# A change to a kernel

A Trainium2 kernel in raw Bass. Each change is traced through the code before it is run; then its result is given, and at the end why.

## The inputs

From the reference program:

~~~python
kernel_name = 'mk_seq_postln_d1_jaxref_r4_c9e7ab'
_drawn_inputs = setup_inputs
def setup_inputs(seed: int=0):
    np.random.seed(seed)
    _w = jnp.asarray
    def _L0_attn_setup():
        import jax, jax.numpy as jnp
        import numpy as np
        B, T, D_MODEL, D_STATE = (8, 512, 256, 64)
        key = jax.random.key(seed)
        ks = jax.random.split(key, 11)
        def lecun(k, shape):
            fan_in = shape[0]
            return jax.random.normal(k, shape, jnp.float32) / jnp.sqrt(jnp.float32(fan_in))
        return {'x': jax.random.normal(ks[0], (B, T, D_MODEL), jnp.float32), 'W_in': lecun(ks[1], (D_MODEL, D_STATE)), 'b_in': jnp.zeros((D_STATE,), jnp.float32), 'W_gate': lecun(ks[2], (D_MODEL, D_MODEL)), 'b_gate': jnp.zeros((D_MODEL,), jnp.float32), 'A': lecun(ks[3], (D_STATE, D_STATE)), 'Bm': lecun(ks[4], (D_STATE, D_STATE)), 'C': lecun(ks[5], (D_MODEL, D_STATE)), 'D': lecun(ks[6], (D_MODEL, D_STATE)), 'W_out': lecun(ks[7], (D_MODEL, D_MODEL)), 'b_out': jnp.zeros((D_MODEL,), jnp.float32)}
    _L0_attn_in = _L0_attn_setup()
    def _L0_ffn_setup():
        import jax, jax.numpy as jnp
        import numpy as np
        def _binarize(w):
            alpha = jax.lax.stop_gradient(jnp.mean(jnp.abs(w), axis=1, keepdims=True))
            bw = alpha * jnp.sign(w)
            return w + jax.lax.stop_gradient(bw - w)
        key = jax.random.key(seed)
        k1, k2, k3, k4, k5 = jax.random.split(key, 5)
        D, H = (256, 1024)
        x = jax.random.normal(k1, (64, 196, D), dtype=jnp.float32)
        w1 = jax.random.normal(k2, (H, D), dtype=jnp.float32) * 0.02
        b1 = jax.random.normal(k3, (H,), dtype=jnp.float32) * 0.02
        w2 = jax.random.normal(k4, (D, H), dtype=jnp.float32) * 0.02
        b2 = jax.random.normal(k5, (D,), dtype=jnp.float32) * 0.02
        return {'x': x, 'w1': w1, 'b1': b1, 'w2': w2, 'b2': b2}
    _L0_ffn_in = _L0_ffn_setup()
    _d = {'L0_attn_x': _L0_attn_in['x'], 'L0_attn_W_in': _L0_attn_in['W_in'], 'L0_attn_b_in': _L0_attn_in['b_in'], 'L0_attn_W_gate': _L0_attn_in['W_gate'], 'L0_attn_b_gate': _L0_attn_in['b_gate'], 'L0_attn_A': _L0_attn_in['A'], 'L0_attn_Bm': _L0_attn_in['Bm'], 'L0_attn_C': _L0_attn_in['C'], 'L0_attn_D': _L0_attn_in['D'], 'L0_attn_W_out': _L0_attn_in['W_out'], 'L0_attn_b_out': _L0_attn_in['b_out'], 'L0_ffn_w1': _L0_ffn_in['w1'], 'L0_ffn_b1': _L0_ffn_in['b1'], 'L0_ffn_w2': _L0_ffn_in['w2'], 'L0_ffn_b2': _L0_ffn_in['b2']}
    _x0 = _d['L0_attn_x']
    _d['L0_attn_x'] = jax.random.normal(jax.random.fold_in(jax.random.key(seed), 1), (2, 4096, 256), dtype=_x0.dtype)
    del _x0
    return _d
def setup_inputs(seed=0):
    import zlib
    import numpy as np
    out = dict(_drawn_inputs(seed))
    spreads = {'L0_attn_b_in': (0.0, 0.52), 'L0_attn_b_gate': (0.0, 0.727), 'L0_attn_b_out': (0.0, 0.1)}
    factors = {'L0_ffn_b1': 8.0, 'L0_ffn_b2': 2.923}
    for name, (base, spread) in spreads.items():
        noise = np.random.default_rng([zlib.crc32(name.encode()), seed]).standard_normal(out[name].shape)
        drawn = base * np.exp(spread * noise) if base else spread * noise
        out[name] = jnp.asarray(drawn.astype(out[name].dtype))
    for name, factor in factors.items():
        out[name] = (out[name] * factor).astype(out[name].dtype)
    return out
~~~

## The kernel

This version passes the check below. Parts that the changes do not touch are left out, as marked.

~~~python
from contextlib import ExitStack
import concourse.bass as bass
from concourse import mybir
F32 = mybir.dt.float32
F16 = mybir.dt.float16
F32R = mybir.dt.float32r
I32 = mybir.dt.int32
ALU = mybir.AluOpType
ACT = mybir.ActivationFunctionType
AX = mybir.AxisListType
P = 128
STEPS = 4
RING = 3
WARM = 40
LN_EPS = 1e-5
# ... lines 16 to 19 left out
def gated_rnn_ffn(nc, x, W_in, b_in, W_gate, b_gate, A, Bm, C, D, W_out, b_out, w1, b1, w2, b2, out):
    BATCH, T, DM = x.shape
    NS = A.shape[0]
    H = w1.shape[0]
    KD = DM // P
    HC = H // P
    CHUNKS = P // BATCH
    L = T // CHUNKS
    NB = L // STEPS
    N = STEPS * P
    T0 = L - WARM
    B0 = T0 // STEPS
    LATE = 5
    GATED = NB - LATE
# ... lines 34 to 38 left out
    out_rows = out.rearrange("b (c s) d -> (b c) s d", s=L)
    with ExitStack() as ctx:
        def sb(name, shape, dt=F32):
            return ctx.enter_context(nc.sbuf_tensor(name, shape, dt))
        def sem(name):
            return ctx.enter_context(nc.semaphore(name))
        xT = sb("xT", [P, NB, KD, N])
        gT = sb("gT", [P, NB, KD, N])
        hu = sb("hu", [P, L + 1, P])
        with nc.sbuf_tensor("w_in", [P, KD, P], F32) as w_in:
            pass
        cd_lo = sb("cd_lo", [P, DM], F32R)
# ... lines 51 to 54 left out
        cd_hi = sb("cd_hi", [P, DM], F32R)
        w1s = sb("w1s", [P, KD, H], F16)
# ... lines 57 to 59 left out
        b1_col = sb("b1_col", [P, HC])
        alpha1 = sb("alpha1", [P, HC])
        alpha2 = sb("alpha2", [P, KD])
        alpha2_row = sb("alpha2_row", [P, DM])
        half_b_out = sb("half_b_out", [P, DM])
        b2_row = sb("b2_row", [P, DM])
        ident = sb("ident", [P, P])
# ... lines 67 to 83 stand in the diff
                nc.sbuf_tensor("w_gate_lo", [P, KD, DM], F32R) as w_gate_lo:
            pass
# ... lines 86 to 92 stand in the diff
        s_wrec = sem("recurrence_weights_in")
# ... lines 94 to 134 left out
        s_hulo = sem("hu_lo_ready")
        s_ymm = sem("y_product")
        s_t = sem("gated_y_ready")
        s_ys = sem("ys_ready")
        s_yhi = sem("ys_hi_ready")
        s_ylo = sem("ys_lo_ready")
        s_wsplit = sem("w_out_parts_ready")
# ... lines 142 to 152 stand in the diff
        s_xlo = sem("x1_lo_ready")
        s_x1b = sem("residual_ready")
        s_f1 = sem("hidden_product")
        s_gelu = sem("gelu_ready")
# ... lines 157 to 169 stand in the diff
            "p b (h s k r) -> p b h s k r", h=2, s=STEPS, k=KD)
        STAGED = 4
        w1_stage = gT[:, NB - 2:NB].rearrange("p b k n -> p (b k n)").rearrange("p (j d) -> p j d", d=DM)
        w2_stage = gT[:, NB - STAGED:NB - 2].rearrange("p b k n -> p (b k n)").rearrange("p (k h) -> p k h", k=KD)
# ... lines 174 to 190 left out
        hid_scale = small[:, 13:14]
# ... lines 192 to 198 stand in the diff
            eng.wait_ge(s_const, 3)
        block = ctx.enter_context(nc.Block())
        @block.sync
        def _(sp):
            for s in range(STEPS):
                sp.dma_start(xrow_buf(0)[:, s, :], x_rows[:, T0 + s, :]).then_inc(s_x0[s], 16)
            for o in range(1, RING):
                sp.dma_start(xrow_buf(o), x_rows[:, T0 + o * STEPS:T0 + (o + 1) * STEPS, :]).then_inc(s_xin[o], 16)
# ... lines 207 to 211 left out
            for o in range(NB - B0 - 1, NB):
                block_o = (B0 + o) % NB
                sp.wait_ge(s_xt, (o - RING + 1) * STEPS)
                sp.dma_start(xrow_buf(o % RING), x_rows[:, block_o * STEPS:(block_o + 1) * STEPS, :]
                             ).then_inc(s_xin[o % RING], 16)
            sp.dma_start(w1_stage, w1.rearrange("(p j) d -> p j d", j=HC)).then_inc(s_w12, 16)
            sp.dma_start(w2_stage, w2.rearrange("(k p) h -> p k h", p=P)).then_inc(s_w12, 16)
# ... lines 219 to 238 stand in the diff
            pool.memset(ident[:, :], 0.0).then_inc(s_ident, 1)
# ... lines 240 to 245 stand in the diff
                               pattern=[[-1, P]], channel_multiplier=1).then_inc(s_const, 1)
# ... lines 247 to 251 left out
            pool.dma_start(b1_col[:, :], b1.rearrange("(p j) -> p j", j=HC)).then_inc(s_wc, 16)
# ... lines 253 to 264 left out
            def hu_low(n, half):
                apart(pool)
                pool.wait_ge(s_huhi, n * 2 + (half + 1 - 2 * WHOLE_Y))
                pool.tensor_tensor(hu_lo[HALVES[half], :, :], beside(n, half), hu_hi[HALVES[half], :, :].bitcast(F32),
                                   ALU.subtract).then_inc(s_hulo, 1)
            def mix(n):
                for m in range(KD):
# ... lines 272 to 351 stand in the diff
            act.dma_start(b_in_col[NS:P, :], b_in.rearrange("(s a) -> s a", a=1)).then_inc(s_bin, 16)
# ... lines 353 to 364 left out
            def gate(j, m):
                act.wait_ge(s_gmm, j * KD + m + 1)
                nc.scalar.activation(gT[:, j, m, :], bank[m][:, :], ACT.Sigmoid,
                                     bias=b_gate_col[:, m:m + 1]).then_inc(s_g, 1)
# ... lines 369 to 397 left out
            def ys_high(n, m, first=False):
                act.wait_ge(s_ys, n * KD + m + 1)
                if m == 0 and not first:
                    act.wait_ge(s_omm, n * 2)
                nc.scalar.activation(ys_hi[:, m, :], gT[:, n, m, :], ACT.Copy).then_inc(s_yhi, 1)
            def x1_hi(n, pair):
                act.wait_ge(s_x1t, n * 2 + pair + 1)
# ... lines 405 to 435 stand in the diff
                if n == GATED + 2:
                    for m in range(KD):
                        ys_high(0, m, first=True)
            for pair in range(2):
                x1_hi(0, pair)
            nc.scalar.activation(small[0:1, 29:30], ident[0:1, 0:1], ACT.Gelu)
# ... lines 442 to 453 stand in the diff
                for k in range(KD):
                    done = nc.tensor.transpose(bank[s][:, k * P:(k + 1) * P],
                                               xrow_buf(slot)[:, s, k * P:(k + 1) * P], ident[:, :])
                done.then_inc(s_xt, 1)
            def u_part(o, j, half, k):
                if k == 0:
                    pe.wait_ge(s_xtr, o * STEPS + 2 * half + 2)
                done = nc.tensor.matmul(bank[4 + half][:, 0:N // 2], w_in[:, k, :],
# ... lines 462 to 621 left out
            with pe.If(differ):
                with pe.Fori(0, CHUNKS) as r:
                    with pe.Fori(0, L // 2) as j:
                        for s in range(2):
                            pe.wait_ge(s_rh, r * (L + 1) + j * 2 + s + 1)
                            scan_step(j * 2 + s, s, s_rscan)
            def whole_y_products(n):
                pe.wait_ge(s_shift, n * STEPS + STEPS)
                for m in range(KD):
                    if n > 0:
                        pe.wait_ge(s_t, n * KD - KD + m + 1)
# ... lines 633 to 648 stand in the diff
                    pe.wait_ge(s_xlo, n * 2 - 1 + pair)
                for e in range(2):
                    tile = 2 * pair + e
                    rows = slice(tile * P, (tile + 1) * P)
                    parts = [(ys, w, k) for k in range(KD)
                             for ys, w in ((ys_hi[:, k, rows], w_out_hi), (ys_hi[:, k, rows], w_out_lo),
                                           (ys_lo[:, k, rows], w_out_hi))]
                    for i, (ys, w, k) in enumerate(parts):
                        done = nc.tensor.matmul(bank[6 + pair][:, e * DM:(e + 1) * DM], ys, w[:, k, :],
                                                start=(i == 0), stop=(i == len(parts) - 1))
                done.then_inc(s_omm, 1)
            def x1_transposes(n, pair):
                pe.wait_ge(s_x1, n * 2 + pair + 1)
                for e in range(2):
                    for k in range(KD):
                        at = (e * KD + k) * P
                        done = nc.tensor.transpose(bank[6 + pair][:, at:at + P],
# ... lines 666 to 678 stand in the diff
            def ffn_out(n, c, first=False):
# ... lines 680 to 686 stand in the diff
                                                w2s[:, c, :], start=(c == 0 and part == 0 and tile % 2 == 0),
                                                stop=(c == HC - 1 and part == 1 and tile % 2 == 1))
                done.then_inc(s_f2, 1)
# ... lines 690 to 707 stand in the diff
            gate_block(GATED + 2, gate_product)
            gate_block(GATED + 3, gate_product)
            for pair in range(2):
                out_products(0, pair, first=True)
            whole_y_products(1)
# ... lines 713 to 719 stand in the diff
            with pe.Fori(1, NB - 2) as i:
                iteration(i, True, True)
            iteration(NB - 2, False, True)
# ... lines 723 to 725 left out
        def _(dve):
# ... lines 727 to 810 left out
            def keep_x(j):
                dve.wait_ge(s_g, j * KD + KD)
                nc.vector.scalar_tensor_tensor(
                    out=xT[:, j].rearrange("p k n -> p (k n)"), in0=gT[:, j].rearrange("p k n -> p (k n)"),
                    scalar=-1.0, in1=xT[:, j].rearrange("p k n -> p (k n)"), op0=ALU.add,
                    op1=ALU.mult)
# ... lines 817 to 868 left out
            with dve.If(differ):
                nc.vector.tensor_copy(guess, end_state).then_inc(s_rh, 1)
                with dve.Fori(1, CHUNKS) as r:
                    dve.wait_ge(s_rh, r * (L + 1))
                    nc.vector.tensor_copy(guess, end_state).then_inc(s_rh, 1)
                dve.wait_ge(s_rh, CHUNKS * (L + 1))
            nc.vector.tensor_copy(small[:, 31:32], inv_scale).then_inc(s_done, 1)
# ... lines 876 to 922 stand in the diff
                    out=x1T[:, n, 1, 2 * pair:2 * pair + 2].rearrange("p s k r -> p (s k r)"),
                    in0=bank[6 + pair][:, :], scalar=X_SCALE,
                    in1=x1T[:, n, 0, 2 * pair:2 * pair + 2].rearrange("p s k r -> p (s k r)"),
# ... lines 926 to 1021 stand in the diff
                        dve.wait_ge(s_shift, step)
                    nc.vector.tensor_copy(hu[0:NS, step, :], hu[0:NS, step + 1, :]).then_inc(s_shift, 1)
# ... lines 1024 to 1086 stand in the diff
    import numpy as _np
# ... lines 1088 to 1097 left out
    args.append(nc.dram_tensor("out_rows", shape, _mybir.dt.float32, kind="ExternalOutput").ap())
# ... lines 1099 to 1101 left out
~~~

## The check

Each version is built for the chip and then run in the instruction-level simulator with its race detector on. The run must end, and the outputs must be finite and agree with the reference within bounds. A version can fail by a data race, a semaphore race, a deadlock, NaN or inf, wrong values, a read of memory that it has not written, or a refusal by the build. The simulator fills memory that was never written with NaN and refuses most reads of bytes that still belong to an earlier tile. The race detector takes semaphore waits and drains, with what follows from them, as order. Queue order serves between TensorE's matmuls and transposes, except in the row-tile case below; on another engine it does not order a compute instruction's write after an earlier compute instruction's read, whatever the distance. It also counts as data races, when nothing orders them, two engines on one PSUM bank and 32-partition quadrant, reads included; two matmuls from different row tiles of one tiling mode into one bank and quadrant; and two Pool instructions in which different Q7 cores both read or both write the same 16 partitions, the cores being counted from each operand's start partition. A wait on an engine's compute instruction covers its earlier compute instructions. Most reads of SBUF or PSUM bytes last written under another tensor's name are refused, padding included.

## Change 1, to the kernel above

~~~diff
--- before.py
+++ after.py
@@ -67,17 +67,15 @@
         ident16 = sb("ident16", [P, P], F16)
         small = sb("small", [P, 32])
         neg_half = sb("neg_half", [P, STEPS])
+        neg_one = sb("neg_one", [P, STEPS])
+        eps = sb("eps", [P, STEPS])
         flag_i = sb("flag_i", [1, 1], I32)
         with nc.sbuf_tensor("xg_hi", [P, 2, KD, N], F32R) as xg_hi, nc.sbuf_tensor("xg_lo", [P, 2, KD, N], F32R) as xg_lo:
             pass
-        g32 = sb("g32", [P, 2, N])
-        with nc.sbuf_tensor("fin", [P, STEPS, DM], F32) as fin:
-            pass
+        x_load = sb("x_load", [P, STEPS, DM])
         hu_hi = sb("hu_hi", [P, STEPS, P], F32R)
         hu_lo = sb("hu_lo", [P, STEPS, P], F32R)
         ys_hi = sb("ys_hi", [P, KD, N], F32R)
-        with nc.sbuf_tensor("x_load", [P, STEPS, DM], F32) as x_load:
-            pass
         ys_lo = sb("ys_lo", [P, KD, N], F32R)
         x1_rows = sb("x1_rows", [P, STEPS, DM])
         with nc.sbuf_tensor("w_gate_hi", [P, KD, DM], F32R) as w_gate_hi, \
@@ -86,7 +84,9 @@
         hid = sb("hid", [P, 3, 2, N], F16)
         stats = sb("stats", [P, 2, STEPS, 6])
         moments = sb("moments", [P, 2, STEPS, 2])
-        rstd = sb("rstd", [P, 2, STEPS])
+        rstd1 = sb("rstd1", [P, STEPS])
+        rstd2 = sb("rstd2", [P, NB, STEPS])
+        shift2 = sb("shift2", [P, NB, STEPS])
         bank = [ctx.enter_context(nc.psum_tensor(f"bank{i}", [P, N], F32)) for i in range(8)]
         s_win = sem("w_in_in")
         s_bin = sem("b_in_in")
@@ -142,11 +142,15 @@
         s_omm = sem("out_product")
         s_xl = sem("x_reloaded")
         s_xb = sem("x_plus_bias_ready")
-        s_ln = sem("norm_chain")
-        s_v1 = sem("first_variance_ready")
+        s_sum1 = sem("first_sum_ready")
+        s_sp1 = sem("first_spread_ready")
+        s_v1 = sem("first_moments_ready")
+        s_e1 = sem("first_variance_with_eps")
         s_rs1 = sem("first_rstd_ready")
-        s_v2 = sem("second_variance_ready")
-        s_rs2 = sem("second_rstd_ready")
+        s_sp2 = sem("second_spread_ready")
+        s_v2 = sem("second_moments_ready")
+        s_e2 = sem("second_norm_steps")
+        s_rs2 = sem("second_scale_and_shift_ready")
         s_x1 = sem("x1_ready")
         s_x1t = sem("x1_transposed")
         s_xhi = sem("x1_hi_ready")
@@ -157,13 +161,16 @@
         s_hhi = sem("hidden_hi_ready")
         s_hlo = sem("hidden_lo_ready")
         s_f2 = sem("ffn_product")
-        s_fin = sem("ffn_sum_ready")
+        s_scaled = sem("ffn_scaled")
         s_r2 = sem("ffn_residual_ready")
         s_or = sem("out_ready")
+        s_or_last = sem("last_out_ready")
         s_st = sem("out_stored")
         cd_t = hid[:, 2].rearrange("p a n -> p (a n)").bitcast(F32)[:, 0:DM]
         def xrow_buf(slot):
             return gT[:, slot].rearrange("p k n -> p (k n)").rearrange("p (s d) -> p s d", d=DM)
+        def pair_of(which):
+            return bank[which][:, :].rearrange("p (e d) -> p e d", d=DM)
         def rows_of(buf, n):
             return buf[:, n].rearrange("p k n -> p (k n)").rearrange("p (s d) -> p s d", d=DM)
         x1T = xT[:, :, :, :].rearrange("p b k n -> p b (k n)").bitcast(F16).rearrange(
@@ -192,7 +199,9 @@
         bound_pow = small[:, 14:15]
         abs_b1 = small[:, 16:16 + HC]
         HALVES = (slice(0, NS), slice(NS, P))
-        WHOLE_Y = 3
+        WHOLE_Y = 2
+        HIDDEN_BANKS = (3, 4, 5)
+        Y_BANK = 2
         def beside(n, half):
             return hu[HALVES[half], bass.ds(n * STEPS + (1 - half), STEPS), :]
         def apart(eng):
@@ -219,20 +228,21 @@
             sp.wait_ge(s_gmm, (GATED + 1) * KD)
             sp.dma_start(x_load[:, :, :], x_rows[:, 0:STEPS, :]).then_inc(s_xl, 16)
             for n in range(1, 4):
-                sp.wait_ge(s_omm, n * 2)
+                sp.wait_ge(s_sum1, n * 2)
                 sp.dma_start(x_load[:, :, :], x_rows[:, n * STEPS:(n + 1) * STEPS, :]).then_inc(s_xl, 16)
             with sp.Fori(0, NB - 4) as i:
                 sp.wait_ge(s_or, i + 1)
                 sp.dma_start(out_rows[:, bass.ds(i * STEPS, STEPS), :], rows_of(gT, i)).then_inc(s_st, 16)
-                sp.wait_ge(s_omm, i * 2 + 8)
+                sp.wait_ge(s_sum1, i * 2 + 8)
                 sp.dma_start(x_load[:, :, :], x_rows[:, bass.ds((i + 4) * STEPS, STEPS), :]).then_inc(s_xl, 16)
             for n in range(NB - 4, NB - 1):
                 sp.wait_ge(s_or, n + 1)
                 sp.dma_start(out_rows[:, n * STEPS:(n + 1) * STEPS, :], rows_of(gT, n)).then_inc(s_st, 16)
-            for done, pair in enumerate((1, 0)):
-                sp.wait_ge(s_or, NB + done)
-                at = L - STEPS + 2 * pair
-                sp.dma_start(out_rows[:, at:at + 2, :], rows_of(gT, NB - 1)[:, 2 * pair:2 * pair + 2, :]).then_inc(s_st, 16)
+            at = L - STEPS
+            sp.wait_ge(s_or_last, 1)
+            sp.dma_start(out_rows[:, at + 2:at + 4, :], rows_of(gT, NB - 1)[:, 2:4, :]).then_inc(s_st, 16)
+            sp.wait_ge(s_or, NB)
+            sp.dma_start(out_rows[:, at:at + 2, :], rows_of(gT, NB - 1)[:, 0:2, :]).then_inc(s_st, 16)
             sp.wait_ge(s_st, 16 * (NB + 1))
         @block.gpsimd
         def _(pool):
@@ -240,6 +250,8 @@
             pool.memset(hu[0:NS, 0, :], 0.0).then_inc(s_h0, 1)
             pool.memset(hu[0:NS, T0, :], 0.0).then_inc(s_h, 1)
             pool.memset(w_in[:, :, 0:NS], 0.0).then_inc(s_h0, 1)
+            pool.memset(neg_one[:, :], -1.0).then_inc(s_e2, 1)
+            pool.memset(eps[:, :], LN_EPS).then_inc(s_e2, 1)
             pool.memset(neg_half[:, :], -0.5).then_inc(s_const, 1)
             pool.wait_ge(s_ident, 1)
             pool.affine_select(out=ident[:, :], in_=ident[:, :], compare_op=ALU.not_equal, fill=1.0, base=0,
@@ -272,80 +284,90 @@
                     apart(pool)
                     pool.wait_ge(s_t, n * KD + m + 1)
                     pool.tensor_tensor(gT[:, n, m, :], gT[:, n, m, :], xT[:, n, m, :], ALU.subtract).then_inc(s_ys, 1)
+            def ys_low(n, m):
+                apart(pool)
+                pool.wait_ge(s_yhi, n * KD + m + 1)
+                pool.tensor_tensor(ys_lo[:, m, :], gT[:, n, m, :], ys_hi[:, m, :].bitcast(F32),
+                                   ALU.subtract).then_inc(s_ylo, 1)
             def add_bias(n):
                 apart(pool)
                 pool.wait_ge(s_xl, n * 16 + 16)
-                pool.tensor_tensor(x1_rows[:, :, :], x_load[:, :, :],
+                pool.tensor_tensor(x_load[:, :, :], x_load[:, :, :],
                                    half_b_out[:, None, :].broadcast_to([P, STEPS, DM]), ALU.add).then_inc(s_xb, 1)
             def residual(n):
                 apart(pool)
                 pool.wait_ge(s_x1, n * 2 + 2)
                 pool.tensor_tensor(rows_of(gT, n), x1_rows[:, :, :],
                                    b2_row[:, None, :].broadcast_to([P, STEPS, DM]), ALU.add).then_inc(s_x1b, 1)
-            def second_sum(n):
-                apart(pool)
-                pool.wait_ge(s_fin, n * 2 + 2)
-                pool.wait_ge(s_x1b, n + 1)
-                pool.tensor_tensor(rows_of(gT, n), fin[:, :, :], rows_of(gT, n), ALU.add).then_inc(s_r2, 1)
             def first_rstd(n, pair):
+                tiles = slice(2 * pair, 2 * pair + 2)
                 apart(pool)
                 pool.wait_ge(s_v1, n * 2 + pair + 1)
-                pool.tensor_tensor(rstd[:, 0, 2 * pair:2 * pair + 2], rstd[:, 0, 2 * pair:2 * pair + 2],
-                                   neg_half[:, 0:2], ALU.pow).then_inc(s_rs1, 1)
-            def second_rstd(n):
+                pool.tensor_tensor(rstd1[:, tiles], moments[:, 0, tiles, 1], eps[:, tiles], ALU.add).then_inc(s_e1, 1)
                 apart(pool)
-                pool.wait_ge(s_v2, n + 1)
-                pool.tensor_tensor(rstd[:, 1, :], rstd[:, 1, :], neg_half[:, :], ALU.pow).then_inc(s_rs2, 1)
-            def iteration(n, stage_y, stage_a, final, split_next=False):
+                pool.wait_ge(s_e1, n * 2 + pair + 1)
+                pool.tensor_tensor(rstd1[:, tiles], rstd1[:, tiles], neg_half[:, tiles], ALU.pow).then_inc(s_rs1, 1)
+            def second_rstd(n, tiles, moments_done, steps_done):
+                apart(pool)
+                pool.wait_ge(s_v2, moments_done)
+                pool.tensor_tensor(rstd2[:, n, tiles], moments[:, 1, tiles, 1], eps[:, tiles], ALU.add)
+                pool.tensor_tensor(shift2[:, n, tiles], moments[:, 1, tiles, 0], neg_one[:, tiles],
+                                   ALU.mult).then_inc(s_e2, 1)
+                apart(pool)
+                pool.wait_ge(s_e2, steps_done + 1)
+                pool.tensor_tensor(rstd2[:, n, tiles], rstd2[:, n, tiles], neg_half[:, tiles], ALU.pow).then_inc(s_e2, 1)
+                apart(pool)
+                pool.wait_ge(s_e2, steps_done + 2)
+                pool.tensor_tensor(shift2[:, n, tiles], shift2[:, n, tiles], rstd2[:, n, tiles],
+                                   ALU.mult).then_inc(s_rs2, 1)
+            ALL_TILES = slice(0, STEPS)
+            def iteration(n, stage_y, stage_a, final):
                 if stage_y:
-                    mix(n + 2)
-                if final:
-                    second_sum(n - 1)
-                if split_next:
-                    hu_low(n + 3, 0)
-                if stage_a:
-                    first_rstd(n + 1, 0)
-                if split_next:
                     apart(pool)
-                    pool.wait_ge(s_rs1, n * 2 + 3)
-                    hu_low(n + 3, 1)
+                    pool.wait_ge(s_xb, n + 2)
+                    hu_low(n + 2, 0)
+                    apart(pool)
+                    pool.wait_ge(s_hulo, n * 2 + 1)
+                    hu_low(n + 2, 1)
                     apart(pool)
                     pool.wait_ge(s_hulo, n * 2 + 2)
                 if stage_a:
-                    first_rstd(n + 1, 1)
+                    for pair in range(2):
+                        first_rstd(n + 1, pair)
+                if final:
+                    second_rstd(n - 1, ALL_TILES, n, n * 2)
+                if stage_y:
+                    mix(n + 2)
+                if stage_a:
                     residual(n + 1)
-                if final:
-                    second_rstd(n - 1)
                 if stage_y:
-                    apart(pool)
-                    pool.wait_ge(s_x1t, n * 2 + 4)
-                    pool.wait_ge(s_x1b, n + 2)
+                    for m in range(KD):
+                        ys_low(n + 2, m)
                     add_bias(n + 2)
             pool.wait_ge(s_const, 3)
             pool.wait_ge(s_done, 1)
             pool.wait_ge(s_hb, 1)
             add_bias(0)
             mix(0)
+            for m in range(KD):
+                ys_low(0, m)
             for pair in range(2):
                 first_rstd(0, pair)
             mix(1)
-            pool.wait_ge(s_x1t, 2)
-            pool.wait_ge(s_x1b, 1)
+            residual(0)
             add_bias(1)
-            iteration(0, True, True, False, split_next=True)
-            with pool.Fori(1, NB - 3) as i:
-                iteration(i, True, True, True, split_next=True)
-            iteration(NB - 3, True, True, True)
+            apart(pool)
+            pool.wait_ge(s_omm, 2)
+            for m in range(KD):
+                ys_low(1, m)
+            pool.wait_ge(s_ylo, 2 * KD)
+            iteration(0, True, True, False)
+            with pool.Fori(1, NB - 2) as i:
+                iteration(i, True, True, True)
             iteration(NB - 2, False, True, True)
             iteration(NB - 1, False, False, True)
-            pool.wait_ge(s_fin, NB * 2 - 1)
-            pool.wait_ge(s_x1b, NB)
-            last = rows_of(gT, NB - 1)
-            pool.tensor_tensor(last[:, 0:2, :], fin[:, 0:2, :], last[:, 0:2, :], ALU.add).then_inc(s_r2, 1)
-            for done, pair in enumerate((1, 0)):
-                tiles = slice(2 * pair, 2 * pair + 2)
-                pool.wait_ge(s_v2, NB + done)
-                pool.tensor_tensor(rstd[:, 1, tiles], rstd[:, 1, tiles], neg_half[:, 0:2], ALU.pow).then_inc(s_rs2, 1)
+            second_rstd(NB - 1, slice(0, 2), NB, NB * 2)
+            second_rstd(NB - 1, slice(2, 4), NB + 1, NB * 2 + 2)
         @block.scalar
         def _(act):
             act.dma_start(w_in[:, :, NS:P], W_in.rearrange("(k p) s -> p k s", p=P)).then_inc(s_win, 16)
@@ -405,31 +427,43 @@
                 nc.scalar.activation(
                     x1T[:, n, 0, 2 * pair:2 * pair + 2].rearrange("p s k r -> p (s k r)"),
                     bank[6 + pair][:, :], ACT.Copy, scale=X_SCALE).then_inc(s_xhi, 1)
-            def hu_high(n, half, first):
-                if half == 0 and not first:
-                    act.wait_ge(s_r2, n - 3)
+            def hu_high(n, half):
+                if half == 0:
+                    act.wait_ge(s_ymm, n * KD)
                 nc.scalar.activation(hu_hi[HALVES[half], :, :], beside(n, half), ACT.Copy).then_inc(s_huhi, 1)
-            def iteration(n, stage_y, stage_a, split_next=False, first=False):
+            def hidden_gelu(n, c):
+                which = HIDDEN_BANKS[c % 3]
+                act.wait_ge(s_f1, n * HC + c + 1)
+                nc.scalar.activation(bank[which][:, :], bank[which][:, :], ACT.Gelu, bias=b1_col[:, c:c + 1],
+                                     scale=alpha1[:, c:c + 1]).then_inc(s_gelu, 1)
+            def hidden_hi(n, c, first=False):
+                act.wait_ge(s_gelu, n * HC + c + 1)
+                if not (first and c < 3):
+                    act.wait_ge(s_f2, n * HC + c - 2 if c >= 3 else n * HC + (-1, 0, -2)[c])
+                nc.scalar.activation(hid[:, c % 3, 0, :], bank[HIDDEN_BANKS[c % 3]][:, :], ACT.Copy,
+                                     scale=hid_scale[:, 0:1]).then_inc(s_hhi, 1)
+            def second_norm(n, tiles):
+                for t in tiles:
+                    done = nc.scalar.activation(rows_of(gT, n)[:, t, :], rows_of(gT, n)[:, t, :], ACT.Identity,
+                                                bias=shift2[:, n, t:t + 1], scale=rstd2[:, n, t:t + 1])
+                return done
+            def iteration(n, stage_y, stage_a, store, first=False):
                 for c in range(HC):
-                    act.wait_ge(s_f1, n * HC + c + 1)
-                    if not (first and c < 2):
-                        act.wait_ge(s_hlo, n * HC + c - 1)
-                    nc.scalar.activation(g32[:, c % 2, :], bank[4 + c % 2][:, :], ACT.Gelu, bias=b1_col[:, c:c + 1],
-                                         scale=alpha1[:, c:c + 1]).then_inc(s_gelu, 1)
-                    act.wait_ge(s_gelu, n * HC + c + 1)
-                    if not (first and c < 3):
-                        act.wait_ge(s_f2, n * HC + c - 2 if c >= 3 else n * HC + (-1, 0, 0)[c])
-                    nc.scalar.activation(hid[:, c % 3, 0, :], g32[:, c % 2, :], ACT.Copy,
-                                         scale=hid_scale[:, 0:1]).then_inc(s_hhi, 1)
-                    if split_next and c in (2, 3):
-                        if c == 2 and not first:
-                            act.wait_ge(s_ymm, n * KD + 3 * KD)
-                        hu_high(n + 3, c - 2, first)
-                    if stage_a and c in (5, 6):
-                        x1_hi(n + 1, c - 5)
-                if stage_y:
-                    for m in range(KD):
-                        ys_high(n + 2, m)
+                    if stage_a and c == 6:
+                        x1_hi(n + 1, 0)
+                    hidden_gelu(n, c)
+                    hidden_hi(n, c, first)
+                    if stage_y and c < 2:
+                        hu_high(n + 2, c)
+                    if store and c == 2:
+                        act.wait_ge(s_rs2, n - 1)
+                        second_norm(n - 2, (0, 1))
+                    if store and c == 3:
+                        second_norm(n - 2, (2, 3)).then_inc(s_or, 1)
+                    if stage_a and c == 6:
+                        x1_hi(n + 1, 1)
+                    if stage_y and c in (6, 7):
+                        ys_high(n + 2, c - 6)
             for n in range(GATED + 2, NB):
                 for m in range(KD):
                     gate(n, m)
@@ -442,12 +476,16 @@
             for m in range(KD):
                 ys_high(1, m)
             act.wait_ge(s_scale, 1)
-            iteration(0, True, True, split_next=True, first=True)
-            with act.Fori(1, NB - 3) as i:
-                iteration(i, True, True, split_next=True)
-            iteration(NB - 3, True, True)
-            iteration(NB - 2, False, True)
-            iteration(NB - 1, False, False)
+            iteration(0, True, True, False, first=True)
+            iteration(1, True, True, False)
+            with act.Fori(2, NB - 2) as i:
+                iteration(i, True, True, True)
+            iteration(NB - 2, False, True, True)
+            iteration(NB - 1, False, False, True)
+            act.wait_ge(s_rs2, NB - 1)
+            second_norm(NB - 2, (0, 1, 2, 3)).then_inc(s_or, 1)
+            act.wait_ge(s_rs2, NB)
+            second_norm(NB - 1, (0, 1)).then_inc(s_or, 1)
         @block.tensor
         def _(pe):
             def transpose_step(o, s, slot):
@@ -633,16 +671,15 @@
                     nc.tensor.matmul(bank[2 + m][:, :], cd_t[:, m * P:(m + 1) * P],
                                      hu[:, bass.ds(n * STEPS, STEPS), :].rearrange("p s r -> p (s r)"),
                                      start=True, stop=True).then_inc(s_ymm, 1)
-            def y_products(n):
+            def y_products(n, m):
                 pe.wait_ge(s_hulo, n * 2 + (2 - 2 * WHOLE_Y))
-                for m in range(KD):
-                    pe.wait_ge(s_t, n * KD - KD + m + 1)
-                    cols = slice(m * P, (m + 1) * P)
-                    parts = ((cd_hi, hu_hi), (cd_lo, hu_hi), (cd_hi, hu_lo))
-                    for i, (w, rows) in enumerate(parts):
-                        done = nc.tensor.matmul(bank[2 + m][:, :], w[:, cols], rows[:, :, :].rearrange("p s r -> p (s r)"),
-                                                start=(i == 0), stop=(i == len(parts) - 1))
-                    done.then_inc(s_ymm, 1)
+                pe.wait_ge(s_t, n * KD + m)
+                cols = slice(m * P, (m + 1) * P)
+                parts = ((cd_hi, hu_hi), (cd_lo, hu_hi), (cd_hi, hu_lo))
+                for i, (w, rows) in enumerate(parts):
+                    done = nc.tensor.matmul(bank[Y_BANK][:, :], w[:, cols], rows[:, :, :].rearrange("p s r -> p (s r)"),
+                                            start=(i == 0), stop=(i == len(parts) - 1))
+                done.then_inc(s_ymm, 1)
             def out_products(n, pair, first=False):
                 pe.wait_ge(s_ylo, n * KD + KD)
                 if not first:
@@ -666,13 +703,16 @@
                                                    x1_rows[:, 2 * pair + e, k * P:(k + 1) * P], ident[:, :])
                 done.then_inc(s_x1t, 1)
             def hidden(n, c, first=False):
+                which = HIDDEN_BANKS[c % 3]
                 if c == 0:
                     pe.wait_ge(s_xlo, n * 2 + 2)
-                if not (first and c < 2):
-                    pe.wait_ge(s_gelu, n * HC + c - 1)
+                if first and c == 0:
+                    pe.wait_ge(s_t, WHOLE_Y * KD)
+                if not (first and c < 3):
+                    pe.wait_ge(s_hlo, n * HC + c - 2 if c >= 3 else n * HC + (-1, 0, -2)[c])
                 for k in range(KD):
                     for part in range(2):
-                        done = nc.tensor.matmul(bank[4 + c % 2][:, :], w1s[:, k, c * P:(c + 1) * P],
+                        done = nc.tensor.matmul(bank[which][:, :], w1s[:, k, c * P:(c + 1) * P],
                                                 x1T[:, n, part, :, k, :],
                                                 start=(k == 0 and part == 0), stop=(k == KD - 1 and part == 1))
                 done.then_inc(s_f1, 1)
@@ -680,7 +720,7 @@
                 pe.wait_ge(s_hlo, n * HC + c + 1)
                 for tile in range(STEPS):
                     if c == 0 and not first and tile % 2 == 0:
-                        pe.wait_ge(s_fin, n * 2 - 1 + tile // 2)
+                        pe.wait_ge(s_r2, n * 2 - 1 + tile // 2)
                     for part in range(2):
                         done = nc.tensor.matmul(bank[tile // 2][:, tile % 2 * DM:(tile % 2 + 1) * DM],
                                                 hid[:, c % 3, part, tile * P:(tile + 1) * P],
@@ -690,18 +730,16 @@
             def iteration(n, stage_y, stage_a, first=False):
                 for c in range(HC):
                     hidden(n, c, first)
-                    if c == 0:
-                        if stage_y and not first:
-                            y_products(n + 2)
-                        if not first:
-                            ffn_out(n - 1, HC - 1)
-                    after = 2 if first else 1
-                    if stage_a and c in (after, after + 1):
-                        out_products(n + 1, c - after)
+                    if c == 0 and not first:
+                        ffn_out(n - 1, HC - 1)
+                    if stage_a and c in (1, 2):
+                        out_products(n + 1, c - 1)
+                    if stage_y and c in (3, 4):
+                        y_products(n + 2, c - 3)
                     if c >= 2:
                         ffn_out(n, c - 2, first)
-                    if stage_a and c in (5, 6):
-                        x1_transposes(n + 1, c - 5)
+                    if stage_a and c in (4, 5):
+                        x1_transposes(n + 1, c - 4)
                 ffn_out(n, HC - 2)
             pe.wait_ge(s_wsplit, 2)
             whole_y_products(0)
@@ -713,7 +751,6 @@
             gate_block(GATED + 4, gate_product)
             for pair in range(2):
                 x1_transposes(0, pair)
-            whole_y_products(2)
             pe.wait_ge(s_wt, 4)
             pe.wait_ge(s_scale, 1)
             iteration(0, True, True, first=True)
@@ -876,47 +913,35 @@
             nc.vector.tensor_copy(small[:, 30:31], inv_scale).then_inc(s_scale, 1)
             def gate_y(n, m):
                 dve.wait_ge(s_ymm, n * KD + m + 1)
-                nc.vector.tensor_tensor(gT[:, n, m, :], bank[2 + m][:, :], gT[:, n, m, :], ALU.mult).then_inc(s_t, 1)
-            def ys_low(n, m):
-                dve.wait_ge(s_yhi, n * KD + m + 1)
-                dve.wait_ge(s_xb, n + 1)
-                nc.vector.tensor_tensor(ys_lo[:, m, :], gT[:, n, m, :], ys_hi[:, m, :].bitcast(F32),
-                                        ALU.subtract).then_inc(s_ylo, 1)
-            PER = 9
+                nc.vector.tensor_tensor(gT[:, n, m, :], bank[Y_BANK][:, :], gT[:, n, m, :], ALU.mult).then_inc(s_t, 1)
+            def whole_y(n, m):
+                dve.wait_ge(s_ymm, n * KD + m + 1)
+                nc.vector.tensor_tensor(gT[:, n, m, :], bank[Y_BANK + m][:, :], gT[:, n, m, :],
+                                        ALU.mult).then_inc(s_t, 1)
             def first_sum(n, pair):
                 dve.wait_ge(s_omm, n * 2 + pair + 1)
                 dve.wait_ge(s_xb, n + 1)
+                nc.vector.scalar_tensor_tensor(out=pair_of(6 + pair), in0=x_load[:, 2 * pair:2 * pair + 2, :], scalar=2.0,
+                                               in1=pair_of(6 + pair), op0=ALU.mult, op1=ALU.add).then_inc(s_sum1, 1)
+            def first_spread(n, pair):
+                dve.wait_ge(s_sum1, n * 2 + pair + 1)
+                for e in range(2):
+                    done = nc.vector.bn_stats(stats[:, 0, 2 * pair + e, :], bank[6 + pair][:, e * DM:(e + 1) * DM])
+                done.then_inc(s_sp1, 1)
+            def first_moments(n, pair):
+                apart(dve)
+                dve.wait_ge(s_sp1, n * 2 + pair + 1)
+                for t in PAIRS[pair]:
+                    done = nc.vector.bn_aggr(moments[:, 0, t, :], stats[:, 0, t, :])
+                done.then_inc(s_v1, 1)
+            def first_norm(n, pair):
+                dve.wait_ge(s_rs1, n * 2 + pair + 1)
                 for e in range(2):
                     t = 2 * pair + e
-                    done = nc.vector.scalar_tensor_tensor(out=x1_rows[:, t, :], in0=x1_rows[:, t, :], scalar=2.0,
-                                                          in1=bank[6 + pair][:, e * DM:(e + 1) * DM], op0=ALU.mult,
-                                                          op1=ALU.add)
-                done.then_inc(s_ln, 1)
-            def spread(which, rows, tiles):
-                for t in tiles:
-                    done = nc.vector.bn_stats(stats[:, which, t, :], rows[:, t, :])
-                done.then_inc(s_ln, 1)
-            def mean_and_variance(which, tiles):
-                for t in tiles:
-                    done = nc.vector.bn_aggr(moments[:, which, t, :], stats[:, which, t, :])
-                done.then_inc(s_ln, 1)
-            def add_eps(which, tiles, done_sem):
-                lo, hi = tiles[0], tiles[-1] + 1
-                nc.vector.tensor_scalar(rstd[:, which, lo:hi], moments[:, which, lo:hi, 1], LN_EPS, None,
-                                        ALU.add).then_inc(done_sem, 1)
-            def normalise(which, rows, tiles, done_sem):
-                for t in tiles:
-                    done = nc.vector.tensor_scalar(rows[:, t, :], rows[:, t, :], moments[:, which, t, 0:1],
-                                                   rstd[:, which, t:t + 1], ALU.subtract, ALU.mult)
-                done.then_inc(done_sem, 1)
+                    done = nc.vector.tensor_scalar(x1_rows[:, t, :], bank[6 + pair][:, e * DM:(e + 1) * DM],
+                                                   moments[:, 0, t, 0:1], rstd1[:, t:t + 1], ALU.subtract, ALU.mult)
+                done.then_inc(s_x1, 1)
             PAIRS = ((0, 1), (2, 3))
-            ALL = (0, 1, 2, 3)
-            def first_norm(n, pair):
-                dve.wait_ge(s_rs1, n * 2 + pair + 1)
-                normalise(0, x1_rows, PAIRS[pair], s_x1)
-            def second_norm(n):
-                dve.wait_ge(s_rs2, n + 1)
-                normalise(1, rows_of(gT, n), ALL, s_or)
             def x1_lo(n, pair):
                 dve.wait_ge(s_xhi, n * 2 + pair + 1)
                 nc.vector.scalar_tensor_tensor(
@@ -926,96 +951,82 @@
                     op0=ALU.mult, op1=ALU.subtract).then_inc(s_xlo, 1)
             def hidden_lo(n, c):
                 dve.wait_ge(s_hhi, n * HC + c + 1)
-                nc.vector.scalar_tensor_tensor(out=hid[:, c % 3, 1, :], in0=g32[:, c % 2, :],
+                nc.vector.scalar_tensor_tensor(out=hid[:, c % 3, 1, :], in0=bank[HIDDEN_BANKS[c % 3]][:, :],
                                                scalar=hid_scale[:, 0:1], in1=hid[:, c % 3, 0, :], op0=ALU.mult,
                                                op1=ALU.subtract).then_inc(s_hlo, 1)
-            def pair_sums(pair):
-                return nc.vector.tensor_tensor(fin[:, 2 * pair:2 * pair + 2, :],
-                                               bank[pair][:, :].rearrange("p (e d) -> p e d", d=DM),
-                                               alpha2_row[:, None, :].broadcast_to([P, 2, DM]), ALU.mult)
-            def ffn_scale(n):
+            def ffn_scale(n, pair):
                 dve.wait_ge(s_f2, n * HC + HC)
-                for pair in range(2):
-                    pair_sums(pair).then_inc(s_fin, 1)
-            def iteration(n, stage_y, stage_a, final, store, base, kept=()):
-                link = base
-                rows2 = rows_of(gT, n - 1) if final else None
-                if store:
-                    second_norm(n - 2)
-                if stage_y:
-                    gate_y(n + 2, 0)
-                if stage_a:
-                    ys_low(n + 1, 0)
-                    ys_low(n + 1, 1)
+                nc.vector.tensor_tensor(pair_of(pair), pair_of(pair),
+                                        alpha2_row[:, None, :].broadcast_to([P, 2, DM]), ALU.mult).then_inc(s_scaled, 1)
+            def second_sum(n, pair):
+                rows = rows_of(gT, n)[:, 2 * pair:2 * pair + 2, :]
+                dve.wait_ge(s_x1b, n + 1)
+                dve.wait_ge(s_scaled, n * 2 + pair + 1)
+                nc.vector.tensor_tensor(rows, pair_of(pair), rows, ALU.add).then_inc(s_r2, 1)
+            def second_spread(n, pair):
+                apart(dve)
+                dve.wait_ge(s_r2, n * 2 + pair + 1)
+                for t in PAIRS[pair]:
+                    done = nc.vector.bn_stats(stats[:, 1, t, :], rows_of(gT, n)[:, t, :])
+                done.then_inc(s_sp2, 1)
+            def second_moments(n):
+                apart(dve)
+                dve.wait_ge(s_sp2, n * 2 + 2)
+                for t in range(STEPS):
+                    done = nc.vector.bn_aggr(moments[:, 1, t, :], stats[:, 1, t, :])
+                done.then_inc(s_v2, 1)
+            def iteration(n, stage_y, stage_a, final, kept=()):
+                if final:
+                    for pair in range(2):
+                        ffn_scale(n - 1, pair)
                 hidden_lo(n, 0)
-                if stage_y:
-                    gate_y(n + 2, 1)
                 if final:
-                    ffn_scale(n - 1)
+                    for pair in range(2):
+                        second_sum(n - 1, pair)
                 hidden_lo(n, 1)
                 if stage_a:
                     first_sum(n + 1, 0)
-                    link += 1
-                    dve.wait_ge(s_ln, link)
-                    spread(0, x1_rows, PAIRS[0])
-                    link += 1
-                    spread0 = link
+                if final:
+                    second_spread(n - 1, 0)
+                if stage_a:
+                    first_spread(n + 1, 0)
+                hidden_lo(n, 2)
+                if final:
+                    second_spread(n - 1, 1)
+                if stage_a:
+                    first_moments(n + 1, 0)
                     first_sum(n + 1, 1)
-                    link += 1
-                    sum1 = link
-                    dve.wait_ge(s_ln, spread0)
-                hidden_lo(n, 2)
+                if final and not stage_a:
+                    dve.wait_ge(s_rs2, n - 1)
+                if final:
+                    second_moments(n - 1)
                 if stage_a:
-                    mean_and_variance(0, PAIRS[0])
-                    link += 1
-                    moments0 = link
-                    dve.wait_ge(s_ln, sum1)
-                    spread(0, x1_rows, PAIRS[1])
-                    link += 1
-                    spread1 = link
-                    dve.wait_ge(s_ln, moments0)
-                    add_eps(0, PAIRS[0], s_v1)
-                if final:
-                    dve.wait_ge(s_r2, n)
-                    spread(1, rows2, PAIRS[0])
-                    link += 1
+                    first_spread(n + 1, 1)
+                for late in kept[:1]:
+                    keep_x(late)
                 hidden_lo(n, 3)
                 if stage_a:
-                    dve.wait_ge(s_ln, spread1)
+                    first_moments(n + 1, 1)
+                    dve.wait_ge(s_x1b, n + 1)
                     first_norm(n + 1, 0)
-                    mean_and_variance(0, PAIRS[1])
-                    link += 1
-                    moments1 = link
-                if final:
-                    spread(1, rows2, PAIRS[1])
-                    link += 1
-                    spread2 = link
-                if stage_a:
-                    dve.wait_ge(s_ln, moments1)
-                    add_eps(0, PAIRS[1], s_v1)
-                if final:
-                    dve.wait_ge(s_ln, spread2)
+                if stage_y:
+                    gate_y(n + 2, 0)
                 hidden_lo(n, 4)
                 if stage_a:
                     first_norm(n + 1, 1)
-                for late in kept[:1]:
+                if stage_y:
+                    gate_y(n + 2, 1)
+                for late in kept[1:2]:
                     keep_x(late)
-                if final:
-                    mean_and_variance(1, ALL)
-                    link += 1
-                    moments2 = link
                 hidden_lo(n, 5)
-                if final:
-                    dve.wait_ge(s_ln, moments2)
-                    add_eps(1, ALL, s_v2)
+                if stage_a:
+                    x1_lo(n + 1, 0)
                 hidden_lo(n, 6)
                 if stage_a:
-                    x1_lo(n + 1, 0)
                     x1_lo(n + 1, 1)
                 hidden_lo(n, 7)
-                for late in kept[1:]:
+                for late in kept[2:]:
                     keep_x(late)
-                return link
             def align(n):
                 for step in range(n * STEPS, (n + 1) * STEPS):
                     if step > 0:
@@ -1024,63 +1035,43 @@
             align(0)
             keep_x(GATED - 1)
             for m in range(KD):
-                gate_y(0, m)
+                whole_y(0, m)
             align(1)
             keep_x(GATED)
-            for m in range(KD):
-                ys_low(0, m)
-            align(2)
             keep_x(GATED + 1)
-            link = 0
             for pair in range(2):
                 first_sum(0, pair)
-                link += 1
-                dve.wait_ge(s_ln, link)
-                spread(0, x1_rows, PAIRS[pair])
-                link += 1
-                dve.wait_ge(s_ln, link)
-                mean_and_variance(0, PAIRS[pair])
-                link += 1
-                dve.wait_ge(s_ln, link)
-                add_eps(0, PAIRS[pair], s_v1)
+                first_spread(0, pair)
+                first_moments(0, pair)
             for pair in range(2):
                 first_norm(0, pair)
             for m in range(KD):
-                gate_y(1, m)
-            dve.wait_ge(s_x1, 2)
-            nc.vector.tensor_tensor(rows_of(gT, 0), x1_rows[:, :, :], b2_row[:, None, :].broadcast_to([P, STEPS, DM]),
-                                    ALU.add).then_inc(s_x1b, 1)
+                whole_y(1, m)
             for pair in range(2):
                 x1_lo(0, pair)
-            at = iteration(0, True, True, False, False, link, kept=(GATED + 2, GATED + 3))
-            at = iteration(1, True, True, True, False, at, kept=(GATED + 4,))
-            with dve.Fori(2, NB - 2) as i:
-                iteration(i, True, True, True, True, i * PER + (at - 2 * PER))
-            at = iteration(NB - 2, False, True, True, True, at + (NB - 4) * PER)
-            at = iteration(NB - 1, False, False, True, True, at)
-            second_norm(NB - 2)
-            link = at
-            last = rows_of(gT, NB - 1)
-            dve.wait_ge(s_f2, NB * HC)
+            iteration(0, True, True, False, kept=(GATED + 2, GATED + 3, GATED + 4))
+            with dve.Fori(1, NB - 2) as i:
+                iteration(i, True, True, True)
+            iteration(NB - 2, False, True, True)
+            iteration(NB - 1, False, False, True)
             for pair in range(2):
-                pair_sums(pair).then_inc(s_fin, 1)
-            dve.wait_ge(s_fin, NB * 2)
-            nc.vector.tensor_tensor(last[:, 2:4, :], fin[:, 2:4, :], last[:, 2:4, :], ALU.add).then_inc(s_ln, 1)
-            dve.wait_ge(s_ln, link + 1)
-            spread(1, last, PAIRS[1])
-            dve.wait_ge(s_r2, NB)
-            spread(1, last, PAIRS[0])
-            dve.wait_ge(s_ln, link + 2)
-            mean_and_variance(1, PAIRS[1])
-            dve.wait_ge(s_ln, link + 3)
-            mean_and_variance(1, PAIRS[0])
-            dve.wait_ge(s_ln, link + 4)
-            add_eps(1, PAIRS[1], s_v2)
-            dve.wait_ge(s_ln, link + 5)
-            add_eps(1, PAIRS[0], s_v2)
-            for done, pair in enumerate((1, 0)):
-                dve.wait_ge(s_rs2, NB + done)
-                normalise(1, last, PAIRS[pair], s_or)
+                ffn_scale(NB - 1, pair)
+            for pair in range(2):
+                second_sum(NB - 1, pair)
+            for pair in range(2):
+                second_spread(NB - 1, pair)
+            dve.wait_ge(s_rs2, NB - 1)
+            for pair in range(2):
+                dve.wait_ge(s_sp2, NB * 2 - 1 + pair)
+                for t in PAIRS[pair]:
+                    done = nc.vector.bn_aggr(moments[:, 1, t, :], stats[:, 1, t, :])
+                done.then_inc(s_v2, 1)
+            dve.wait_ge(s_rs2, NB + 1)
+            for t in PAIRS[1]:
+                row = rows_of(gT, NB - 1)[:, t, :]
+                done = nc.vector.tensor_scalar(row, row, rstd2[:, NB - 1, t:t + 1], shift2[:, NB - 1, t:t + 1],
+                                               ALU.mult, ALU.add)
+            done.then_inc(s_or_last, 1)
 _INS = ['L0_attn_x', 'L0_attn_W_in', 'L0_attn_b_in', 'L0_attn_W_gate', 'L0_attn_b_gate', 'L0_attn_A', 'L0_attn_Bm',
         'L0_attn_C', 'L0_attn_D', 'L0_attn_W_out', 'L0_attn_b_out', 'L0_ffn_w1', 'L0_ffn_b1', 'L0_ffn_w2', 'L0_ffn_b2']
 def kernel(**inputs):
~~~

### Trace

1. Inventory, in diff order.
 - SBUF: `neg_one`, `eps` added; `g32`, `fin` gone; `x_load` becomes a live tensor; `rstd` becomes `rstd1`, `rstd2[NB]`, `shift2[NB]`.
 - Semaphores: `s_ln` and `s_fin` go; `s_sum1`, `s_sp1`, `s_e1`, `s_sp2`, `s_e2`, `s_scaled`, `s_or_last` arrive.
 - `WHOLE_Y` 3→2, hidden banks 3,4,5, y bank 2.
 - SP: reloads wait on `s_sum1`; the last two stores change their waits.
 - Pool: gains `ys_low`, eps and shift arithmetic, `residual(0)`; loses `second_sum`.
 - ACT: Gelu in place in PSUM; second norm by Identity.
 - PE: one y bank, new waits and order.
 - DVE: first sum and FFN scaling in PSUM, second sum, new interleaving and tail.

2. Sizes: BATCH=2, so CHUNKS=64, L=64, NB=16, N=512, GATED=11. The released xg area is 2×8192 B. Old layout over it: `g32` 4096, `hu_hi` 2048, `hu_lo` 2048, `ys_hi` 4096, `ys_lo` 4096. New layout: `x_load` 4096, then the same four. These four keep their offsets in the released area, but `x_load` moves from xg_lo's second slot to xg_hi's slot 0. Does a gate block still read that slot when the DMA lands? The load waits `s_gmm` ≥ 24, blocks 0 to 11. Whether block 12 or later reads xg_hi slot 0 is in left-out lines. The printed waits cover blocks 0 to 11, and this stays a risk, not a finding.

3. Hidden bank rotation. `hidden(n, c)` for c=3 waits `s_hlo` ≥ 8n+1, which is hidden_lo(n,0), the last reader of bank 3. For c=0, n≥1, bank 3 was last used by c=6: value 8(n-1)+7 = 8n-1, matching -1. c=1: bank 4, c=7, 8n. c=2: bank 5, c=5, 8n-2. The same numbers on `s_f2` guard `hid`. ACT's Gelu, then Copy (waits `s_gelu`), then DVE (waits `s_hhi`) are serial on the bank. First trip: bank 3 was read by whole_y(1,1), closed by `s_t` ≥ 4. That also puts PE's `cd_t` reads before `hid[:, 2]` is overwritten.

4. Y bank. `y_products(2,0)` waits `s_t` ≥ 4 and `s_hulo` ≥ 2; `y_products(2,1)` waits 5, gate_y(2,0), so bank 2 is free. `hu_high(2,0)` waits `s_ymm` ≥ 4, so no product still reads `hu_hi`; Pool's `hu_lo` write inherits this through `s_huhi`. With align(2) gone, is block 2 misaligned? `beside(2, 0)` reads steps 9..12 for the lower half and `beside(2, 1)` 8..11 for the upper, which is the unshifted layout. align(1) writes only steps 4..7. Correct.

5. First norm. `first_sum` has one PSUM input and one SBUF input, legal on VectorE. It computes 2(x+b/2)+product as before. Spread waits `s_sum1`, moments wait `s_sp1`, Pool waits `s_v1`, then its pow waits `s_e1`, and DVE waits `s_rs1`. Reuse of `rstd1` is ordered because `s_v1` for the next block follows the old norm on DVE. Old reads of `moments[:, 0]` by Pool finished before `s_rs1`; DVE's own finished before the later `s_sp1` value. `x1_rows` is rewritten after `s_x1b` ≥ n+1 (residual(n)) and after x1_lo(n), which implies the transposes.

6. `x_load` reuse. Load n waits `s_sum1` ≥ 2n, both reads of block n-1; in-place add_bias waits 16n+16. In the loop, load 4 follows store 0, whose `s_or` comes in ACT iteration 2; add_bias(4) ends Pool iteration 2. No cycle, since ACT's norm needs only `s_rs2` from Pool iteration 1. One load is outstanding at a time, so `s_xl` is exact.

7. `s_e2` starts at 2 from the two memsets. second_rstd(0) has steps_done 2: shift gives 3, pow 4, waits 3 and 4. second_rstd(14) has 30. The tail uses 32 and 34, after 2+15·2=32. `s_v2` reaches 15, then 16, 17; `s_rs2` the same. The unsignalled `rstd2` add is covered by the following increment. `eps` is written before the later `s_const` memset, ahead of Pool's wait.

8. May DVE overwrite `moments[:, 1]` while Pool reads? In iteration n, second_moments(n-1) follows first_sum's `s_xb` ≥ n+2. That is add_bias(n+1), the last op of Pool iteration n-1, after second_rstd(n-2). At n=15 there is no first_sum, but `dve.wait_ge(s_rs2, n - 1)` stands there; the tail has a wait on 15. `stats[:, 1]` reuse is covered by waits on DVE's own later `s_scaled` and `s_r2`. Closed.

9. FFN banks 0 and 1. Scaling in place, then `second_sum` waits `s_scaled`; PE's ffn_out(n,0) waits `s_r2` ≥ 2n-1 and 2n, exactly second_sum(n-1,0/1). `s_x1b` ≥ n for block n-1 is residual(n-1), already past. `s_or` totals 14+1+1=16; pair 1 of the last block uses `s_or_last`. The two tail writers touch different rows.

10. `ys_low` on Pool. Writing `ys_lo` after the previous out product: ys_high(n,0) waits `s_omm` ≥ 2n, and Pool waits on `s_yhi`. residual(n) overwriting gT after Pool's read is ordered through `s_ylo`, `s_omm`, `s_x1`. GpSimd touches only SBUF everywhere.

11. Deadlock walk, iteration n. PE at c=4 stops for gate_y(n+2,0). That needs hidden_lo(n,3) and first_norm(n+1,0), which need ffn_out(n,0) (c=2), out products (c=1,2) and Pool's first_rstd after hu_low (ACT c=0,1). All were issued earlier. Transposes at c=4 and 5 need norms after hidden_lo 3 and 4; hidden_hi(4) needs ffn_out(n,1), at c=3. ACT's x1_hi at c=6 needs those transposes. ys_high at c=6,7 needs Pool's mix, fed by gate_y after hidden_lo 3 and 4. Prologue: ys_low(0) feeds out_products(0); first_rstd(0) precedes mix(1), matching DVE, which norms before whole_y(1). No cycle.

12. Values: Identity with scale rstd and bias (-1·mean)·rstd equals the subtract-and-multiply form. The Trainium skill allows per-partition pointer scale and bias. It does not say whether such a pointer may be indexed by a loop register, as `rstd2[:, n, t:t+1]` is.

13. Weighing: every printed count matches and no cycle was found. The riskiest new access is the DMA into `x_load` over old xg_hi slot 0, held by `sp.wait_ge(s_gmm, (GATED + 1) * KD)`, whose sufficiency past block 11 rests on unprinted lines. The riskiest fully visible access, the `moments[:, 1]` rewrite, is closed by `s_xb` and `s_rs2`. A pass is the forecast, with a data race as the leftover.

Verdict before the run: it passes the check (chance of passing: 72 in 100).

### Result

The version passed the check. It also gave the right result on a Trainium2 chip.

## Why change 1 passed

A near version failed with a data race:

~~~text
RaceCondition: Single-core race (core 0)
WRITE(moments) without proper synchronization with prior op READ(moments) which is Pool instruction #274, but this WRITE is only synchronized with Pool instructions through #273.
Prior Instruction I-458 :  PL TensorTensor wait:S[second_moments_ready]>=14 out=[dt.float32@rstd2_set+52:[[64, 128], [1, 4]]] in=[dt.float32@moments_set+9:[[16, 128], [2, 4]], dt.float32@eps_set:[[4, 128], [1, 4]]] op=AluOpType.add 
Current Instruction I-3909 : DVE BNStatsAggregate wait:S[second_spread_ready]>=30 out=[dt.float32@moments_set+8:[[16, 128], [1, 2]]] in=[dt.float32@stats_set+24:[[48, 128], [1, 6]]] 
~~~

From that version to this one:

~~~diff
--- before.py
+++ after.py
@@ -997,4 +997,6 @@
                     first_moments(n + 1, 0)
                     first_sum(n + 1, 1)
+                if final and not stage_a:
+                    dve.wait_ge(s_rs2, n - 1)
                 if final:
                     second_moments(n - 1)
@@ -1059,4 +1061,5 @@
             for pair in range(2):
                 second_spread(NB - 1, pair)
+            dve.wait_ge(s_rs2, NB - 1)
             for pair in range(2):
                 dve.wait_ge(s_sp2, NB * 2 - 1 + pair)
~~~

The change moves the epsilon add to Pool, so `second_rstd` reads `moments[:, 1]` there while DVE rewrites it with `bn_aggr`. In the old kernel DVE's `add_eps` did that read, and Pool touched only `rstd`.

Up to n=14, DVE passes `first_sum(n + 1, 1)` first. Its wait `s_xb` ≥ n+2 is met by `add_bias(n + 1)`, the end of Pool iteration n-1, behind `second_rstd(n - 2)`. In iteration 15 `stage_a` is False and that wait goes. There `if final and not stage_a: dve.wait_ge(s_rs2, n - 1)` waits for 14, the completion of `second_rstd(13)`.

The near version lacked it. Its message names that pair: Pool I-458 waits `second_moments_ready` ≥ 14 and writes `rstd2` at +52, which is 13·4, so block 13. The DVE write waits `second_spread_ready` ≥ 30, which is `second_moments(14)`. Synchronization reached only Pool #273, likely the last power of `first_rstd(15, 1)`, just before #274.

The tail's `dve.wait_ge(s_rs2, NB - 1)` waits for 15 and protects `second_rstd(14)` likewise. A tail race with only that wait missing is not run. The rule is the check's: a write after another engine's read needs semaphore order. The skill's account of independent engines agrees.

The trace in hindsight. Step 8 decided it: it named the Pool read against the DVE rewrite, derived `s_xb` ≥ n+2, and found both replacements, 14 at n=15 and 15 in the tail. The message confirms that hazard for block 13. Step 2 rested on left-out gate-block lines for the bytes now under `x_load`; the run reported no race there, but those lines stay unprinted. Step 12 left open whether a pointer scale and bias may be indexed by the loop register; the build, the simulator and the right result on the chip settle that for this form.

To carry over. When a read of a reused buffer moves to another engine, check the rewrite's order in every specialised trip and in the tail, since a wait that comes from an optional stage disappears where that stage is switched off.
